# A change to a kernel

A Trainium2 kernel in Tile. Each change is traced through the code before it is run; then its result is given, and at the end why.

## The inputs

From the reference program:

~~~python
kernel_name = 'mk_sandwich_d2_jaxref_r8_b8f403'
~~~

The reference program's inputs, by name, type and shape:

~~~text
L0_attn_x: float32 [4, 1024, 128]
L0_attn_W_in: float32 [512, 128]
L0_attn_conv_w: float32 [256, 1, 3]
L0_attn_conv_b: float32 [256]
L0_attn_W_xproj: float32 [40, 256]
L0_attn_W_dt: float32 [256, 8]
L0_attn_b_dt: float32 [256]
L0_attn_A_log: float32 [256, 16]
L0_attn_D: float32 [256]
L0_attn_W_out: float32 [128, 256]
L0_ffn_gate_w: float32 [8, 128]
L0_ffn_W1: float32 [8, 128, 512]
L0_ffn_b1: float32 [8, 512]
L0_ffn_W2: float32 [8, 512, 128]
L0_ffn_b2: float32 [8, 128]
L0_ffn_sW1: float32 [128, 512]
L0_ffn_sb1: float32 [512]
L0_ffn_sW2: float32 [512, 128]
L0_ffn_sb2: float32 [128]
L1_attn_Wq: float32 [128, 512]
L1_attn_Wkv: float32 [128, 1024]
L1_attn_Wout: float32 [512, 128]
L1_attn_lambda_q1: float32 [32]
L1_attn_lambda_k1: float32 [32]
L1_attn_lambda_q2: float32 [32]
L1_attn_lambda_k2: float32 [32]
L1_attn_gamma: float32 [64]
L1_ffn_ln1_w: float32 [128]
L1_ffn_ln1_b: float32 [128]
L1_ffn_ln2_w: float32 [128]
L1_ffn_ln2_b: float32 [128]
L1_ffn_smha_sim: float32 [128, 8]
L1_ffn_smha_gates: float32 [8]
L1_ffn_q_proj: float32 [8, 128, 128]
L1_ffn_k_proj: float32 [8, 128, 128]
L1_ffn_v_proj: float32 [8, 128, 128]
L1_ffn_o_proj: float32 [8, 128, 128]
L1_ffn_moe_sim: float32 [128, 8]
L1_ffn_moe_gates: float32 [8]
L1_ffn_w1: float32 [8, 128, 128]
L1_ffn_w2: float32 [8, 128, 128]
~~~

## The kernel

This version passes the check below. Parts that the changes do not touch are left out, as marked.

~~~python
import math
from contextlib import ExitStack
import concourse.bass as bass
import concourse.tile as tile
from concourse import mybir
from concourse._compat import with_exitstack
from concourse.masks import make_causal_mask, make_identity
F32 = mybir.dt.float32
AF = mybir.ActivationFunctionType
ALU = mybir.AluOpType
AX = mybir.AxisListType
PSUM = bass.MemoryType.PSUM
DRAM = bass.MemoryType.DRAM
P = 128
B, T, C = 4, 1024, 128
NB = T // P
HALF = 512
# ... lines 18 to 20 left out
E, FF = 8, 512
NK = FF // P
H, HD = 8, 32
LAMBDA_INIT = 0.8 - 0.6 * math.exp(-0.3 * 1)
RMS_EPS = 1e-8
LAG = 3
QG = 2
V_CW, V_CB, V_BDT, V_D, V_A = 0, 3, 4, 5, 6
NV = V_A + NS
def bc(ap, shape):
    return ap.unsqueeze(len(shape) - 1).to_broadcast(shape)
@with_exitstack
def model_kernel(ctx: ExitStack, tc: tile.TileContext, a: dict, out: bass.AP):
    nc = tc.nc
    const = ctx.enter_context(tc.tile_pool(name="const", bufs=1))
    small = ctx.enter_context(tc.tile_pool(name="small", bufs=3))
    x_d = a["x"].rearrange("b (n p) c -> b p n c", p=P)
    out_d = out.rearrange("b (n p) c -> b p n c", p=P)
    xs = [const.tile([P, NB, C], F32, name=f"x{b}") for b in range(B)]
# ... lines 40 to 61 left out
    ident = const.tile([P, P], F32, name="ident")
    make_identity(nc, ident)
    eps = const.tile([P, 1], F32, name="eps")
    nc.vector.memset(eps, LN_EPS)
    before = const.tile([P, E, E], F32, name="before")
# ... lines 67 to 69 left out
    def ln_stats(src, n):
        st = small.tile([P, NB, 6], F32, name="ln_st")
        mv = small.tile([P, NB, 2], F32, name="ln_mv")
# ... lines 73 to 77 left out
        rs = small.tile([P, NB], F32, name="ln_rs")
        nc.vector.reciprocal(rs[:, 0:n], sd[:, 0:n])
        return mv, rs
    def layernorm(dst, src, n):
        mv, rs = ln_stats(src, n)
        for i in range(n):
            nc.vector.tensor_scalar(
                dst[:, i, :], src[:, i, :], mv[:, i, 0:1], rs[:, i : i + 1], ALU.subtract, ALU.mult
            )
    def add_layernorm(dst, src, n, pool):
        y = pool.tile([P, n, C], F32, name="ln_y")
        layernorm(y, src, n)
        nc.vector.tensor_tensor(dst, dst, y, ALU.add)
    def transpose_blocks(dst, src, n, pool, tag):
        for g in range(0, n, 4):
            ps = pool.tile([P, HALF], F32, name="tr_ps", tag=tag)
            m = min(4, n - g)
            for i in range(m):
                nc.tensor.transpose(ps[:, i * P : (i + 1) * P], src[:, g + i, :], ident)
            nc.scalar.copy(dst[:, g * P : (g + m) * P], ps[:, 0 : m * P])
# ... lines 98 to 122 left out
    f1 = tc.alloc_tile_pool(name="f1", bufs=1, side="right")
    f2 = tc.alloc_tile_pool(name="f2", bufs=2, side="right")
    with ExitStack() as ph:
        ps = ph.enter_context(tc.tile_pool(name="l0_ps", bufs=2, space=PSUM))
        ps_y = ph.enter_context(tc.tile_pool(name="m_psy", bufs=1, space=PSUM))
        ps_h = ph.enter_context(tc.tile_pool(name="f_psh", bufs=2, space=PSUM))
        ps_e = ph.enter_context(tc.tile_pool(name="f_pse", bufs=1, space=PSUM))
        ps_s = ph.enter_context(tc.tile_pool(name="m_pss", bufs=1, space=PSUM))
# ... lines 131 to 136 left out
        def mamba(p1, p2, p3):
            xnTs = {}
            def front(b, h):
                if h == 0:
                    xn = p1.tile([P, NB, C], F32, name="m_xn")
# ... lines 142 to 145 left out
                    transpose_blocks(xnTs[b][:, 1 : T + 1], xn, NB, ps, "l0")
                xnT, t0 = xnTs[b], h * HALF
                uc = p2.tile([P, 2, HALF], F32, name="m_uc")
                zs = p2.tile([P, 2, HALF], F32, name="m_zs")
                for j in range(2):
                    pp = ps.tile([P, HALF], F32, name="m_pp", tag="l0")
                    for k in range(3):
                        nc.tensor.matmul(
                            pp, w_u[:, k, j * P : (j + 1) * P], xnT[:, t0 + k : t0 + k + HALF], start=k == 0, stop=k == 2
                        )
                    pin(nc.scalar.activation(uc[:, j, :], pp, AF.Silu, bias=vec[:, j, V_CB : V_CB + 1]))
                for j in range(2):
                    pp = ps.tile([P, HALF], F32, name="m_pp", tag="l0")
                    nc.tensor.matmul(
                        pp, w_in[:, DE + j * P : DE + (j + 1) * P], xnT[:, t0 + 1 : t0 + 1 + HALF], start=True, stop=True
                    )
                    pin(nc.scalar.activation(zs[:, j, :], pp, AF.Silu))
                proj = p2.tile([NPROJ, HALF], F32, name="m_proj")
                pp = ps.tile([P, HALF], F32, name="m_pp", tag="l0")
                for j in range(2):
                    nc.tensor.matmul(pp[0:NPROJ, :], w_x[:, j, :], uc[:, j, :], start=j == 0, stop=j == 1)
                nc.scalar.copy(proj, pp[0:NPROJ, :])
                bc_d = dr.tile([NPROJ, HALF], F32, name="m_bcd")
                nc.sync.dma_start(bc_d, proj)
                delta = p2.tile([P, 2, HALF], F32, name="m_delta")
                du = p2.tile([P, 2, HALF], F32, name="m_du")
# ... lines 172 to 174 left out
                for j in range(2):
                    bdt = vec[:, j, V_BDT : V_BDT + 1]
                    pp = ps.tile([P, HALF], F32, name="m_pp", tag="l0")
                    nc.tensor.matmul(pp, w_dt[:, j * P : (j + 1) * P], proj[0:DTR, :], start=True, stop=True)
                    nc.scalar.activation(ex[:, j, :], pp, AF.Abs, bias=bdt)
                    nc.vector.tensor_scalar(delta[:, j, :], pp, bdt, 0.0, ALU.add, ALU.max)
                pin(nc.scalar.activation(ex, ex, AF.Exp, scale=-1.0))
                pin(nc.scalar.activation(lg, ex, AF.Ln, bias=1.0))
                nc.gpsimd.tensor_scalar(ro, ex, 1.0, -1.0, ALU.add, ALU.add)
                nc.gpsimd.tensor_tensor(ex, ex, ro, ALU.subtract)
                nc.vector.tensor_tensor(delta, delta, lg, ALU.add)
                nc.vector.tensor_tensor(delta, delta, ex, ALU.add)
                nc.vector.tensor_tensor(du, delta, uc, ALU.mult)
                return uc, zs, bc_d, delta, du
            ready = front(0, 0)
            yield 30
            for g in range(2 * B):
                b, h = g // 2, g % 2
                uc, zs, bc_d, delta, du = ready
                if h == 0:
                    state = p2.tile([P, 2, NS], F32, name="m_state")
                y_ps = [ps_y.tile([P, HALF], F32, name=f"m_y{j}") for j in range(2)]
                for n in range(NS):
# ... lines 198 to 201 left out
                    for j in range(2):
                        da = p3.tile([P, HALF], F32, name="m_da", bufs=6)
                        pin(nc.scalar.activation(da, delta[:, j, :], AF.Exp, scale=neg_a[:, j, n : n + 1]))
                        hb = p3.tile([P, HALF], F32, name="m_hb", bufs=6)
                        nc.gpsimd.tensor_tensor(hb, du[:, j, :], bt, ALU.mult)
                        hh = ps_s.tile([P, HALF], F32, name="m_hh")
                        nc.vector.tensor_tensor_scan(
                            hh, da, hb, 0.0 if h == 0 else state[:, j, n : n + 1], ALU.mult, ALU.add
                        )
                        if h == 0:
                            nc.vector.tensor_copy(state[:, j, n : n + 1], hh[:, HALF - 1 : HALF])
                        nc.vector.tensor_tensor(hb, hh, ct, ALU.mult)
                        nc.tensor.matmul(y_ps[j], ident, hb, start=n == 0, stop=n == NS - 1)
                    yield 5.2
                    if n == NS - 7 and g + 1 < 2 * B:
                        ready = front((g + 1) // 2, (g + 1) % 2)
                        yield 8
                y = uc
                for j in range(2):
                    nc.vector.scalar_tensor_tensor(
                        y[:, j, :], uc[:, j, :], vec[:, j, V_D : V_D + 1], y_ps[j], ALU.mult, ALU.add
                    )
                nc.vector.tensor_tensor(y, y, zs, ALU.mult)
                po = ps.tile([P, 4, C], F32, name="m_po", tag="l0")
# ... lines 226 to 232 stand in the diff
            xn = f2.tile([P, 4, C], F32, name="f_xn")
            layernorm(xn, xh, 4)
            xnT = f2.tile([P, HALF], F32, name="f_xnT")
            transpose_blocks(xnT, xn, 4, ps, "l0")
            lg = ps.tile([P, 4, E], F32, name="f_lg", tag="l0")
            for i in range(4):
                nc.tensor.matmul(lg[:, i, :], xnT[:, i * P : (i + 1) * P], gate_w, start=True, stop=True)
            mx = f1.tile([P, 4], F32, name="f_mx")
            nc.vector.tensor_reduce(mx, lg, AX.X, ALU.max)
            pr = f1.tile([P, 4, E], F32, name="f_pr")
            nc.vector.tensor_tensor(pr, lg, bc(mx, [P, 4, E]), ALU.subtract)
            pin(nc.scalar.activation(pr, pr, AF.Exp))
            s2 = f1.tile([P, 4, E], F32, name="f_s2")
            top2(s2, pr, 4, f1)
            nc.vector.tensor_tensor(pr, pr, s2, ALU.mult)
            comb = f1.tile([P, 4, E + 1], F32, name="f_comb")
            nc.vector.memset(comb[:, :, E : E + 1], 1.0)
            normalized(comb[:, :, 0:E], pr, 4, f1)
            combT = f2.tile([E + 1, HALF], F32, name="f_combT")
            tp = ps.tile([P, HALF], F32, name="f_ct", tag="l0")
            for i in range(4):
                nc.tensor.transpose(tp[0 : E + 1, i * P : (i + 1) * P], comb[:, i, :], ident)
            nc.scalar.copy(combT, tp[0 : E + 1, :])
            cb_d = dr.tile([E, HALF], F32, name="f_cbd")
            nc.sync.dma_start(cb_d, combT[0:E, :])
            yield 10
            def up(e):
                ht = f2.tile([P, NK, HALF], F32, name="f_ht")
                for k in range(NK):
                    hp = ps_h.tile([P, HALF], F32, name="f_hp")
                    nc.tensor.matmul(hp, w1[:, e, k * P : (k + 1) * P], xnT, start=True, stop=True)
                    i = e * NK + k
                    pin(nc.scalar.activation(ht[:, k, :], hp, AF.Gelu, bias=b1[:, i : i + 1]))
# ... lines 266 to 268 left out
            ht = up(E)
            for i, e in enumerate(order):
                nxt = up(order[i + 1]) if e < E - 1 or e == E else None
                yp = ps_e.tile([P, HALF], F32, name="f_yp")
                if e == E:
                    nc.tensor.matmul(yp, b2, combT, start=True, stop=False)
                for k in range(NK):
                    nc.tensor.matmul(yp, w2[:, e, k, :], ht[:, k, :], start=k == 0 and e < E, stop=k == NK - 1)
                if e == E:
                    nc.scalar.copy(acc, yp)
                else:
                    cb = f2.tile([P, HALF], F32, name="f_cb")
                    nc.sync.dma_start(cb, cb_d[e, :].partition_broadcast(P))
                    nc.vector.tensor_tensor(cb, yp, cb, ALU.mult)
                    nc.gpsimd.tensor_tensor(acc, acc, cb, ALU.add)
                ht = nxt
                yield 10
# ... lines 286 to 292 stand in the diff
                if running is None and ready:
                    running = experts(*ready.pop(0))
                    at_f = max(at_f, at_m)
                if running is not None and at_f <= at_m:
                    took = next(running, None)
                    if took is None:
                        running = None
                    else:
                        at_f += took
                    continue
                took = next(m, "end")
                if took == "end":
                    break
                if took is None:
                    ready.append(halves.pop(0))
                else:
                    at_m += took
            return running, ready
        halves = [(b, h) for b in range(B) for h in range(2)]
# ... lines 312 to 316 left out
        wb = ctx.enter_context(tc.tile_pool(name="wb", bufs=1, reuse_waits="tile"))
        w_q = load(wb, "w_q", [P, 2 * H * HD], a["w_q"], nc.sync)
        w_kv = load(wb, "w_kv", [P, 4 * H * HD], a["w_kv"], nc.sync)
        w_out = load(wb, "w_out", [P, 4, C], a["w_out"].rearrange("(k p) c -> p k c", p=P), nc.sync)
        lams = load(wb, "lams", [P, 4, HD], a["lams"].partition_broadcast(P).rearrange("p (k d) -> p k d", k=4), nc.sync)
        gam = load(wb, "gam", [P, 1], a["gam"].unsqueeze(1), nc.sync)
        lnw = load(wb, "lnw", [P, 4, C], a["lnw"].partition_broadcast(P).rearrange("p (k d) -> p k d", k=4), nc.sync)
        sims = load(wb, "sims", [P, 2 * E], a["sims"], nc.sync)
        gates = load(wb, "gates", [P, 2 * E], a["gates"].partition_broadcast(P), nc.sync)
        ew = {}
        for nm in ("q_proj", "k_proj", "v_proj", "o_proj", "e_w1", "e_w2"):
            ew[nm] = load(wb, nm, [P, E, P], a[nm].rearrange("e c h -> c e h"), nc.sync)
        for _ in running or ():
            pass
        for bh in ready:
            for _ in experts(*bh):
                pass
    f2.release()
    f1.release()
    wa.release()
    with ExitStack() as ph:
        p1 = ph.enter_context(tc.tile_pool(name="d1", bufs=1))
        p2 = ph.enter_context(tc.tile_pool(name="d2", bufs=2))
# ... lines 340 to 345 stand in the diff
        nc.vector.tensor_reduce(le, lm, AX.X, ALU.add)
        nc.scalar.activation(le, le, AF.Exp)
        nlam = p1.tile([P, 1], F32, name="d_nlam")
        nc.vector.tensor_tensor(nlam, le[:, 1:2], le[:, 0:1], ALU.subtract)
# ... lines 350 to 386 stand in the diff
                                g = slice((2 * s + c) * HD, (2 * s + c + 1) * HD)
                                if nm == "q":
# ... lines 389 to 517 stand in the diff
        ps = ph.enter_context(tc.tile_pool(name="r_ps", bufs=3, space=PSUM))
        ps_y = ph.enter_context(tc.tile_pool(name="r_psy", bufs=1, space=PSUM))
        ps_2 = ph.enter_context(tc.tile_pool(name="r_ps2", bufs=2, space=PSUM))
        causal = p1.tile([P, P], F32, name="causal")
        make_causal_mask(nc, causal, mask_val=-3.0e38)
        ones = p1.tile([P, P], F32, name="ones")
        nc.vector.memset(ones, 1.0)
        sq = p1.tile([P, 2 * E], F32, name="r_sq")
        nc.vector.tensor_tensor(sq, sims, sims, ALU.mult)
        cs = ps.tile([P, 2 * E], F32, name="r_cs", tag="rps")
        nc.tensor.matmul(cs, ones, sq, start=True, stop=True)
        nc.scalar.activation(sq, cs, AF.Sqrt)
        nc.vector.tensor_scalar_max(sq, sq, 1e-12)
        rq = p1.tile([P, 2 * E], F32, name="r_rq")
        nc.vector.reciprocal(rq, sq)
        simn = p1.tile([P, 2 * E], F32, name="r_simn")
        nc.vector.tensor_tensor(simn, sims, rq, ALU.mult)
        nc.scalar.activation(gates, gates, AF.Sigmoid)
        sel4 = p1.tile([P, E, P], F32, name="sel4")
        for g in range(4):
            rows = slice(g * 32, (g + 1) * 32)
            nc.vector.tensor_copy(sel4[rows, :, :], bc(ident[rows, g * 32 : g * 32 + E], [32, E, P]))
        def spread_rows(w, nm, bufs):
            wT = p1.tile([P, T], F32, name=nm, bufs=bufs)
            for g in range(2):
                tp = ps.tile([P, HALF], F32, name="r_tw", tag="rps")
                for i in range(4):
                    nc.tensor.transpose(tp[:, i * P : (i + 1) * P], w[:, g * 4 + i, :, :].rearrange("p a c -> p (a c)"), ident)
                nc.scalar.copy(wT[:, g * HALF : (g + 1) * HALF], tp)
            return wT
        def spread(wT, e, h):
            out = ps_2.tile([P, 2, HALF], F32, name="r_bp", tag="rps2")
            for j in range(2):
                g = (e % 4 + j) * 32
                nc.tensor.matmul(
                    out[:, j, :],
                    sel4[g : g + 32, e + j, :],
                    wT[g : g + 32, h * HALF : (h + 1) * HALF],
                    start=True,
                    stop=True,
                )
            return out
        def weighted(src, wT, h, nm):
            ts = [p1.tile([P, 4, HALF], F32, name=nm, bufs=2) for _ in range(2)]
            for e in range(0, E, 2):
                bp = spread(wT, e, h)
                nc.vector.tensor_tensor(
                    ts[e // 4][:, e % 4 : e % 4 + 2, :], bp, src.unsqueeze(1).to_broadcast([P, 2, HALF]), ALU.mult
                )
            return ts
        def affine(t, k):
            for o, op in ((0, ALU.mult), (1, ALU.add)):
                w = lnw[:, k + o, :].unsqueeze(1).to_broadcast([P, NB, C])
                nc.vector.tensor_tensor(t, t, w, op)
        def gating(rw, nT, n, k):
            sq = p2.tile([P, NB, C], F32, name="g_sq", tag="r_pt")
            nc.scalar.activation(sq, n, AF.Square)
            nn = p1.tile([P, NB], F32, name="g_nn")
            nc.vector.tensor_reduce(nn, sq, AX.X, ALU.add)
            nc.scalar.activation(nn, nn, AF.Sqrt)
            nc.vector.tensor_scalar_max(nn, nn, 1e-12)
            rn = p1.tile([P, NB], F32, name="g_rn")
            nc.vector.reciprocal(rn, nn)
            lp = ps.tile([P, NB, E], F32, name="g_lp", tag="rps")
# ... lines 582 to 584 left out
            nc.vector.tensor_tensor(l, lp, bc(rn, [P, NB, E]), ALU.mult)
            nc.vector.tensor_tensor(l, l, gates[:, k * E : (k + 1) * E].unsqueeze(1).to_broadcast([P, NB, E]), ALU.subtract)
# ... lines 587 to 589 left out
            nc.vector.tensor_reduce(no, on, AX.X, ALU.max)
# ... lines 591 to 593 left out
            nc.vector.tensor_tensor(t2, t2, bc(no, [P, NB, E]), ALU.mult)
            nc.vector.tensor_tensor(on, on, t2, ALU.max)
            nc.vector.tensor_scalar_max(l, l, 0.0)
            nc.scalar.activation(l, l, AF.Exp)
# ... lines 598 to 604 left out
        def batch(b):
# ... lines 606 to 617 left out
            wT = spread_rows(rw, "r_wT", 2)
            yield 11
            qkv = {nm: p1.tile([P, T], F32, name=f"r_{nm}", bufs=1 if nm == "v_proj" else 2) for nm in ("q_proj", "k_proj", "v_proj")}
            for h in range(2):
                cols = slice(h * HALF, (h + 1) * HALF)
                ns = weighted(nT[:, cols], wT, h, "r_ns")
                yield 3
                for nm in ("q_proj", "k_proj", "v_proj"):
                    pp = ps.tile([P, HALF], F32, name="r_pp", tag="rps")
                    for e in range(E):
                        nc.tensor.matmul(pp, ew[nm][:, e, :], ns[e // 4][:, e % 4, :], start=e == 0, stop=e == E - 1)
                    nc.scalar.copy(qkv[nm][:, cols], pp)
                    yield 7
            q, k = qkv["q_proj"], qkv["k_proj"]
            v = p1.tile([P, NB * P], F32, name="r_v", bufs=2)
            transpose_blocks(v, qkv["v_proj"].rearrange("p (n c) -> p n c", c=P), NB, ps, "rps")
            yield 2
            hs = xin
            se = p1.tile([P, NB], F32, name="r_se")
            ri = p1.tile([P, NB], F32, name="r_ri")
            for h in range(2):
                pT = p1.tile([P, NB, 4, P], F32, name="r_pT")
                for qb in range(h * 4, h * 4 + 4):
                    nk = (qb + 1) * P
                    sp = ps_2.tile([P, T], F32, name="r_sp", tag="rps2")
                    for c in range(0, nk, HALF):
                        cols = slice(c, min(c + HALF, nk))
                        nc.tensor.matmul(sp[:, cols], q[:, qb * P : nk], k[:, cols], start=True, stop=True)
                    nc.vector.tensor_tensor(sp[:, qb * P : nk], sp[:, qb * P : nk], causal, ALU.add)
                    m = small.tile([P, 1], F32, name="r_m")
                    nc.vector.tensor_reduce(m, sp[:, 0:nk], AX.X, ALU.max)
                    nc.vector.tensor_scalar_mul(m, m, -SC)
                    pt = p2.tile([P, T], F32, name="r_pt")
                    nc.scalar.activation(pt[:, 0:nk], sp[:, 0:nk], AF.Exp, bias=m, scale=SC, accum_out=se[:, qb : qb + 1])
                    tp = ps_2.tile([P, NB, P], F32, name="r_tp", tag="rps2")
                    for kb in range(qb + 1):
                        nc.tensor.transpose(tp[:, kb, :], pt[:, kb * P : (kb + 1) * P], ident)
                    nc.scalar.copy(pT[:, 0 : qb + 1, qb - h * 4, :], tp[:, 0 : qb + 1, :])
                    yield 3 + qb * 0.5
                op = ps.tile([P, 4, P], F32, name="r_op", tag="rps")
                for kb in range(h * 4 + 4):
                    lo = max(0, kb - h * 4)
                    nc.tensor.matmul(
                        op[:, lo:, :], v[:, kb * P : (kb + 1) * P], pT[:, kb, lo:, :], start=kb == 0, stop=kb == h * 4 + 3
                    )
                oT = p1.tile([P, HALF], F32, name="r_oT", tag="r_half")
                nc.scalar.copy(oT, op.rearrange("p a c -> p (a c)"))
                nc.vector.reciprocal(ri[:, h * 4 : h * 4 + 4], se[:, h * 4 : h * 4 + 4])
                yield 5
                as_ = weighted(oT, wT, h, "r_as")
                yield 3
                for i in range(4):
                    po = ps.tile([P, C], F32, name="r_po", tag="rps")
                    for e in range(E):
                        nc.tensor.matmul(po, as_[e // 4][:, e % 4, i * P : (i + 1) * P], ew["o_proj"][:, e, :], start=e == 0, stop=e == E - 1)
                    n = h * 4 + i
                    nc.vector.scalar_tensor_tensor(hs[:, n, :], po, ri[:, n : n + 1], xin[:, n, :], ALU.mult, ALU.add)
                    yield 2.5
            n2 = p1.tile([P, NB, C], F32, name="r_n", bufs=2)
            layernorm(n2, hs, NB)
            affine(n2, 2)
            yield 6
            nT = p1.tile([P, T], F32, name="r_nT", bufs=2)
            transpose_blocks(nT, n2, NB, ps, "rps")
            yield 3
            gating(rw, nT, n2, 1)
            wT = spread_rows(rw, "r_wT2", 1)
            yield 11
            for h in range(2):
                cols = slice(h * HALF, (h + 1) * HALF)
                yp = ps_y.tile([P, HALF], F32, name="r_yp")
                def up(e):
                    it = p2.tile([P, 2, HALF], F32, name="r_it")
                    for j in range(2):
                        ip = ps.tile([P, HALF], F32, name="r_ip", tag="rps")
                        nc.tensor.matmul(ip, ew["e_w1"][:, e + j, :], nT[:, cols], start=True, stop=True)
                        nc.scalar.activation(it[:, j, :], ip, AF.Gelu)
                    nc.vector.tensor_tensor(it, it, spread(wT, e, h), ALU.mult)
                    return it
                it = up(0)
                for e in range(0, E, 2):
                    nxt = up(e + 2) if e < E - 2 else None
                    for j in range(2):
                        nc.tensor.matmul(yp, ew["e_w2"][:, e + j, :], it[:, j, :], start=e + j == 0, stop=e + j == E - 1)
                    it = nxt
                    yield 4
                yT = p1.tile([P, 4, P], F32, name="r_yT", tag="r_half")
                nc.vector.tensor_copy(yT.rearrange("p a c -> p (a c)"), yp)
                tp = ps.tile([P, 4, C], F32, name="r_tp2", tag="rps")
                for i in range(4):
# ... lines 708 to 714 stand in the diff
        waiting = list(range(B))
        streams = [[0.0, batch(waiting.pop(0))], [float(LEAD), batch(waiting.pop(0))]]
        while streams:
            st = min(streams, key=lambda x: x[0])
            took = next(st[1], None)
            if took is not None:
                st[0] += took
            elif waiting:
                st[1] = batch(waiting.pop(0))
            else:
                streams.remove(st)
def kernel(**inputs):
    import numpy as np
    import concourse.bacc as bacc
    from concourse.bass_utils import run_bass_kernel_spmd as run
    def L0(n):
# ... lines 731 to 735 left out
    arrays = {
        "x": L0("attn_x"),
        "w_in": L0("attn_W_in").T,
# ... lines 739 to 748 left out
        "conv": L0("attn_conv_w")[:, 0, :].T.reshape(-1),
        "w_x": np.concatenate([w_x[nb:], w_x[:nb]], axis=0).T,
        "w_dt": L0("attn_W_dt").T,
        "w_o": L0("attn_W_out").T,
        "gate_w": L0("ffn_gate_w").T,
        "w1": L0("ffn_W1"),
        "sw1": L0("ffn_sW1"),
        "b1": np.concatenate([L0("ffn_b1"), L0("ffn_sb1")[None]], axis=0).reshape(-1, P).T,
# ... lines 757 to 760 left out
        "w_kv": L1("attn_Wkv"),
        "w_out": L1("attn_Wout"),
# ... lines 763 to 780 left out
    res = nc.dram_tensor("out_dram", (B, T, C), F32, kind="ExternalOutput").ap()
# ... lines 782 to 785 left out
~~~

## The check

Each version is built for the chip and then run in the instruction-level simulator with its race detector on. The run must end, and the outputs must be finite and agree with the reference within bounds. A version can fail by a data race, a semaphore race, a deadlock, NaN or inf, wrong values, a read of memory that it has not written, or a refusal by the build. The simulator fills memory that was never written with NaN and refuses most reads of bytes that still belong to an earlier tile. Tile gives a tile its slot at its first write; tiles of one tag take their slots in the order in which the code first writes them, while other ready work may be reordered; a deadlock over slots is found when the kernel is built.

## Change 1, to the kernel above

~~~diff
--- before.py
+++ after.py
@@ -226,7 +226,7 @@
                 for i in range(4):
                     for j in range(2):
                         nc.tensor.matmul(po[:, i, :], y[:, j, i * P : (i + 1) * P], w_o[:, j, :], start=j == 0, stop=j == 1)
-                add_layernorm(xs[b][:, h * 4 : h * 4 + 4, :], po, 4, small)
+                add_layernorm(xs[b][:, h * 4 : h * 4 + 4, :], po, 4, p1)
                 yield None
         def experts(b, h):
             xh = xs[b][:, h * 4 : h * 4 + 4, :]
@@ -286,7 +286,7 @@
             tp = ps.tile([P, 4, C], F32, name="f_tp", tag="l0")
             for i in range(4):
                 nc.tensor.transpose(tp[:, i, :], acc[:, i * P : (i + 1) * P], ident)
-            add_layernorm(xh, tp, 4, small)
+            add_layernorm(xh, tp, 4, f1)
         def side_by_side(m):
             ready, running, at_m, at_f = [], None, 0.0, 0.0
             while True:
@@ -340,6 +340,16 @@
         dr = ph.enter_context(tc.tile_pool(name="d_dram", bufs=2, space=DRAM))
         ps_s = ph.enter_context(tc.tile_pool(name="d_pss", bufs=3, space=PSUM))
         ps_v = ph.enter_context(tc.tile_pool(name="d_psv", bufs=2, space=PSUM))
+        mvs = p1.tile([P, B * NB, 2], F32, name="d_mvs")
+        for b in range(B):
+            st = p2.tile([P, NB, 6], F32, name="d_st")
+            for i in range(NB):
+                nc.vector.bn_stats(st[:, i, :], xs[b][:, i, :])
+                nc.vector.bn_aggr(mvs[:, b * NB + i, :], st[:, i, :])
+        rss = p1.tile([P, B * NB], F32, name="d_rss")
+        for part in (slice(0, (B - 1) * NB), slice((B - 1) * NB, B * NB)):
+            nc.scalar.activation(rss[:, part], mvs[:, part, 1], AF.Sqrt, bias=eps)
+            nc.vector.reciprocal(rss[:, part], rss[:, part])
         lm = p1.tile([P, 2, HD], F32, name="d_lm")
         nc.vector.tensor_tensor(lm, lams[:, 0:4:2, :], lams[:, 1:4:2, :], ALU.mult)
         le = p1.tile([P, 2], F32, name="d_le")
@@ -350,37 +360,47 @@
         nc.vector.tensor_scalar_add(nlam, nlam, -LAMBDA_INIT)
         for k in range(4):
             nc.vector.tensor_scalar(w_out[:, k, :], w_out[:, k, :], gam, 1.0 - LAMBDA_INIT, ALU.mult, ALU.mult)
-        for b in range(B):
-            xn = p1.tile([P, NB, C], F32, name="d_xn")
-            layernorm(xn, xs[b], NB)
-            xnT = p1.tile([P, T], F32, name="d_xnT")
-            transpose_blocks(xnT, xn, NB, ps_v, "dpv")
-            v = p1.tile([P, NB, 2 * H * HD], F32, name="d_v")
-            for i in range(NB):
-                pp = ps_v.tile([P, HALF], F32, name="d_pp", tag="dpv")
-                nc.tensor.matmul(pp, xnT[:, i * P : (i + 1) * P], w_kv[:, 2 * H * HD :], start=True, stop=True)
-                nc.scalar.copy(v[:, i, :], pp)
-            oT = p1.tile([P, 4, T], F32, name="d_oT")
-            ses = p1.tile([P, NB, H, 2], F32, name="d_ses", bufs=2)
-            qk = {}
-            def queries_keys(hp):
+        sum2 = p1.tile([P, 16, 2], F32, name="d_sum2")
+        nc.vector.memset(sum2, 0.0)
+        for a in range(2):
+            nc.vector.memset(sum2[a * 64 : (a + 1) * 64, :, a : a + 1], 1.0)
+        sel2 = p1.tile([P, 2, 64], F32, name="d_sel2")
+        for g in range(4):
+            rows = slice(g * 32, (g + 1) * 32)
+            nc.vector.tensor_copy(sel2[rows, :, :], bc(ident[rows, g * 32 : g * 32 + 2], [32, 2, 64]))
+        class Batch:
+            def __init__(self, b):
+                self.b, self.qk, self.v, self.oT = b, {}, {}, {}
+                self.ses = p2.tile([P, NB, H, 2], F32, name="d_ses")
+            def front(self):
+                xn = p1.tile([P, NB, C], F32, name="d_w")
+                for i in range(NB):
+                    n = self.b * NB + i
+                    nc.vector.tensor_scalar(
+                        xn[:, i, :], xs[self.b][:, i, :], mvs[:, n, 0:1], rss[:, n : n + 1], ALU.subtract, ALU.mult
+                    )
+                self.xnT = p1.tile([P, T], F32, name="d_xnT")
+                for g in range(2):
+                    def turn(ps, g=g):
+                        for i in range(4):
+                            nc.tensor.transpose(ps[:, i * P : (i + 1) * P], xn[:, g * 4 + i, :], ident)
+                    yield turn, lambda ps, g=g: nc.scalar.copy(self.xnT[:, g * HALF : (g + 1) * HALF], ps)
+            def heads(self, hp):
                 for a in range(2):
                     q = p2.tile([P, T], F32, name="d_q", bufs=4)
                     k = p2.tile([P, HALF], F32, name="d_k", bufs=4)
-                    qk[2 * hp + a] = q, k
+                    self.qk[2 * hp + a] = q, k
                 for w, sc, nm in ((w_q, HD**-0.5, "q"), (w_kv, 1.0, "k")):
-                    st = p2.tile([P, T], F32, name=f"d_{nm}s", bufs=1)
+                    st = p1.tile([P, T], F32, name="d_qks")
                     for c in range(2):
                         cols = slice(c * HALF, (c + 1) * HALF)
-                        pp = ps_v.tile([P, HALF], F32, name="d_pp", tag="dpv")
-                        nc.tensor.matmul(pp, w[:, hp * P : (hp + 1) * P], xnT[:, cols], start=True, stop=True)
-                        nc.vector.tensor_scalar_mul(st[:, cols], pp, sc)
-                        if c == 0:
-                            yield
+                        def project(ps):
+                            nc.tensor.matmul(ps, w[:, hp * P : (hp + 1) * P], self.xnT[:, cols], start=True, stop=True)
+                        yield project, lambda ps: nc.scalar.activation(st[:, cols], ps, AF.Copy, scale=sc)
                     fl = dr.tile([P, T], F32, name=f"d_{nm}f")
                     nc.sync.dma_start(fl, st)
                     for a in range(2):
-                        q, k = qk[2 * hp + a]
+                        q, k = self.qk[2 * hp + a]
                         for s in range(2):
                             src = slice((2 * a + s) * HD, (2 * a + s + 1) * HD)
                             for c in range(2):
@@ -389,129 +409,241 @@
                                     nc.sync.dma_start(q[g, :], fl[src, :])
                                 else:
                                     nc.sync.dma_start(k[g, :], fl[src, c * HALF : (c + 1) * HALF])
-                    yield
-            class Unit:
-                def __init__(self, h, qb, wT):
-                    self.h, self.qb, self.wT = h, qb, wT
-                    self.sp, self.pe = [], []
-                    self.se = ses[:, qb, h, :]
-                def products(self):
-                    q, k = qk[self.h]
-                    for s in range(2):
-                        sp = ps_s.tile([P, T], F32, name="d_sp")
-                        for c in range(2):
-                            g = slice((2 * s + c) * HD, (2 * s + c + 1) * HD)
+                v = self.v[hp] = p2.tile([P, NB, P], F32, name="d_v")
+                for g in range(2):
+                    def project(ps):
+                        for i in range(4):
+                            t0 = (g * 4 + i) * P
                             nc.tensor.matmul(
-                                sp[:, c * HALF : (c + 1) * HALF],
-                                q[g, self.qb * P : (self.qb + 1) * P],
-                                k[g, :],
+                                ps[:, i * P : (i + 1) * P],
+                                self.xnT[:, t0 : t0 + P],
+                                w_kv[:, 2 * H * HD + hp * P : 2 * H * HD + (hp + 1) * P],
                                 start=True,
                                 stop=True,
                             )
-                        self.sp.append(sp)
-                def exponents(self, s):
-                    m = small.tile([P, 1], F32, name="d_m", bufs=6)
-                    nc.vector.tensor_reduce(m, self.sp[s], AX.X, ALU.max, negate=True)
-                    pt = p2.tile([P, T], F32, name=f"d_pt{s}", tag=f"d_pt{s}", bufs=LAG + 2 - s)
-                    nc.scalar.activation(pt, self.sp[s], AF.Exp, bias=m, accum_out=self.se[:, s : s + 1])
-                    self.pe.append(pt)
-                def factor(self):
-                    self.cf = small.tile([P, 1], F32, name="d_cf", bufs=6)
-                    nc.vector.reciprocal(self.cf, self.se[:, 1:2])
-                    nc.vector.tensor_scalar(self.cf, self.cf, self.se[:, 0:1], nlam, ALU.mult, ALU.mult)
-                def combined(self):
-                    p, p_2 = self.pe
-                    if self.h % 2 == 0:
-                        nc.gpsimd.tensor_scalar_mul(p_2, p_2, self.cf)
-                        nc.gpsimd.tensor_tensor(p, p, p_2, ALU.add)
-                    else:
-                        nc.vector.scalar_tensor_tensor(p, p_2, self.cf, p, ALU.mult, ALU.add)
-                def turned(self, c):
-                    a, qi = self.h % 2, self.qb % QG
-                    tp = ps_v.tile([P, 4, P], F32, name="d_tp", tag="dpv")
-                    for i in range(4):
-                        kb = c * 4 + i
-                        nc.tensor.transpose(tp[:, i, :], self.pe[0][:, kb * P : (kb + 1) * P], ident)
-                    nc.scalar.copy(self.wT[c][:, :, a, qi * P : (qi + 1) * P], tp)
-                def values(self, c):
-                    hp, g = self.h // 2, self.qb // QG
-                    op = ps_v.tile([P, QG * P], F32, name="d_op", tag="dpv")
-                    for i in range(4):
-                        for a in range(2):
-                            h = 2 * hp + a
+                    yield project, lambda ps: nc.scalar.copy(v[:, g * 4 : g * 4 + 4, :].rearrange("p n c -> p (n c)"), ps)
+            def tail(self):
+                sp = p1.tile([P, NB * 4, 16, 2], F32, name="d_sp1")
+                s1 = self.ses[:, :, :, 0].rearrange("p n (j a) -> p (n j) a", a=2)
+                nc.vector.tensor_copy(sp, s1.unsqueeze(2).to_broadcast([P, NB * 4, 16, 2]))
+                sT = p1.tile([P, T], F32, name="d_sT")
+                rn = p1.tile([P, T], F32, name="d_rn")
+                def squares(sq, h, js):
+                    for j in js:
+                        nc.scalar.activation(sq[:, j, :], self.oT[j][:, h * HALF : (h + 1) * HALF], AF.Square)
+                sq = p1.tile([P, 4, HALF], F32, name="d_w")
+                for h in range(2):
+                    cols = slice(h * HALF, (h + 1) * HALF)
+                    def turn(ps):
+                        for i in range(4):
+                            blk = sp[:, (h * 4 + i) * 4 : (h * 4 + i + 1) * 4, :, :]
+                            nc.tensor.transpose(ps[:, i * P : (i + 1) * P], blk.rearrange("p j r a -> p (j r a)"), ident)
+                    yield turn, lambda ps: nc.scalar.activation(sT[:, cols], ps, AF.Copy, scale=RMS_EPS)
+                    squares(sq, 0, (2 * h, 2 * h + 1))
+                for h in range(2):
+                    cols = slice(h * HALF, (h + 1) * HALF)
+                    def sums(ps):
+                        for j in range(4):
                             nc.tensor.matmul(
-                                op[a * 64 : (a + 1) * 64, :],
-                                v[:, c * 4 + i, h * 64 : (h + 1) * 64],
-                                self.wT[c][:, i, a, :],
-                                start=i == 0,
-                                stop=i == 3,
+                                ps[j * 32 : (j + 1) * 32, :],
+                                sum2.rearrange("p r a -> p (r a)"),
+                                sq[:, j, :],
+                                start=True,
+                                stop=True,
                             )
-                    dst = oT[:, hp, g * QG * P : (g + 1) * QG * P]
-                    if c == 0:
-                        nc.vector.tensor_copy(dst, op)
-                    else:
-                        nc.vector.tensor_tensor(dst, dst, op, ALU.add)
-            for _ in queries_keys(0):
-                pass
-            with tc.manual_schedule():
-                units, last = [], H * NB - 1
-                prep = iter(())
-                for n in range(H * NB + LAG + QG + 1):
-                    if n <= last:
-                        hp, g, qi, a = n // (2 * NB), n // (2 * QG), n // 2 % QG, n % 2
-                        if n % (2 * NB) == 0 and hp < H // 2 - 1:
-                            prep = queries_keys(hp + 1)
-                        if n % (2 * QG) == 0:
-                            wT = [p2.tile([P, 4, 2, QG * P], F32, name=f"d_wT{c}") for c in range(2)]
-                        u = Unit(2 * hp + a, g * QG % NB + qi, wT)
-                        units.append(u)
+                    yield sums, lambda ps: nc.scalar.copy(rn[:, cols], ps)
+                    if h == 0:
+                        sq = p1.tile([P, 4, HALF], F32, name="d_w")
+                        squares(sq, 1, (0, 1))
+                        yield None
+                        squares(sq, 1, (2, 3))
+                nc.scalar.activation(rn, rn, AF.Sqrt, scale=1.0 / (2 * HD))
+                nc.gpsimd.tensor_tensor(rn, rn, sT, ALU.add)
+                yield None
+                nc.vector.reciprocal(rn, rn)
+                for h in range(2):
+                    cols = slice(h * HALF, (h + 1) * HALF)
+                    for j in range(4):
+                        rows = slice(j * 32, (j + 1) * 32)
+                        def spread(ps):
+                            nc.tensor.matmul(
+                                ps, sel2[rows, :, :].rearrange("k a c -> k (a c)"), rn[rows, cols], start=True, stop=True
+                            )
+                        yield spread, lambda ps: nc.vector.tensor_tensor(
+                            self.oT[j][:, cols], self.oT[j][:, cols], ps, ALU.mult
+                        )
+                pr = p1.tile([P, NB, C], F32, name="d_w")
+                mv = p1.tile([P, NB, 2], F32, name="d_mv")
+                st = p2.tile([P, NB, 6], F32, name="d_st")
+                for i in range(NB):
+                    def project(ps):
+                        for j in range(4):
+                            nc.tensor.matmul(
+                                ps[:, 0:C], self.oT[j][:, i * P : (i + 1) * P], w_out[:, j, :], start=j == 0, stop=j == 3
+                            )
+                    yield project, lambda ps: nc.scalar.copy(pr[:, i, :], ps[:, 0:C])
+                    nc.vector.bn_stats(st[:, i, :], pr[:, i, :])
+                    nc.vector.bn_aggr(mv[:, i, :], st[:, i, :])
+                rs = p1.tile([P, NB], F32, name="d_rs")
+                nc.scalar.activation(rs, mv[:, :, 1], AF.Sqrt, bias=eps)
+                yield None
+                nc.vector.reciprocal(rs, rs)
+                for g in range(2):
+                    for i in range(g * 4, g * 4 + 4):
+                        nc.vector.tensor_scalar(
+                            pr[:, i, :], pr[:, i, :], mv[:, i, 0:1], rs[:, i : i + 1], ALU.subtract, ALU.mult
+                        )
+                    yield None
+                nc.vector.tensor_tensor(xs[self.b], xs[self.b], pr, ALU.add)
+        class Unit:
+            def __init__(self, batch, h, qb, wT):
+                self.batch, self.h, self.qb, self.wT = batch, h, qb, wT
+                self.pe = [None, None]
+                self.se = batch.ses[:, qb, h, :]
+            def products(self):
+                q, k = self.batch.qk[self.h]
+                self.sp = [ps_s.tile([P, T], F32, name="d_sp") for _ in range(2)]
+                for s in (1, 0):
+                    for c in range(2):
+                        g = slice((2 * s + c) * HD, (2 * s + c + 1) * HD)
+                        nc.tensor.matmul(
+                            self.sp[s][:, c * HALF : (c + 1) * HALF],
+                            q[g, self.qb * P : (self.qb + 1) * P],
+                            k[g, :],
+                            start=True,
+                            stop=True,
+                        )
+            def maximum(self, s):
+                self.m = small.tile([P, 1], F32, name="d_m", bufs=6)
+                nc.vector.tensor_reduce(self.m, self.sp[s], AX.X, ALU.max, negate=True)
+            def exponents(self, s):
+                pt = self.pe[s] = p2.tile([P, T], F32, name=f"d_pt{s}", tag=f"d_pt{s}", bufs=LAG + 2 - 2 * s)
+                nc.scalar.activation(pt, self.sp[s], AF.Exp, bias=self.m, accum_out=self.se[:, s : s + 1])
+            def factor(self):
+                self.cf = small.tile([P, 1], F32, name="d_cf", bufs=6)
+                nc.vector.reciprocal(self.cf, self.se[:, 1:2])
+                nc.vector.tensor_scalar(self.cf, self.cf, self.se[:, 0:1], nlam, ALU.mult, ALU.mult)
+            def combined(self):
+                p, p_2 = self.pe
+                if self.h % 2 == 0:
+                    nc.gpsimd.tensor_tensor(p_2, p_2, self.cf.to_broadcast([P, T]), ALU.mult)
+                    nc.gpsimd.tensor_tensor(p, p, p_2, ALU.add)
+                else:
+                    nc.vector.scalar_tensor_tensor(p, p_2, self.cf, p, ALU.mult, ALU.add)
+            def turned(self, c):
+                a, qi = self.h % 2, self.qb % QG
+                tp = ps_v.tile([P, 4, P], F32, name="d_tp", tag="dpv")
+                for i in range(4):
+                    kb = c * 4 + i
+                    nc.tensor.transpose(tp[:, i, :], self.pe[0][:, kb * P : (kb + 1) * P], ident)
+                nc.scalar.copy(self.wT[c][:, :, a, qi * P : (qi + 1) * P], tp)
+            def values(self, c):
+                hp, g = self.h // 2, self.qb // QG
+                op = ps_v.tile([P, QG * P], F32, name="d_op", tag="dpv")
+                for i in range(4):
+                    for a in range(2):
+                        nc.tensor.matmul(
+                            op[a * 64 : (a + 1) * 64, :],
+                            self.batch.v[hp][:, c * 4 + i, a * 64 : (a + 1) * 64],
+                            self.wT[c][:, i, a, :],
+                            start=i == 0,
+                            stop=i == 3,
+                        )
+                if hp not in self.batch.oT:
+                    self.batch.oT[hp] = p2.tile([P, T], F32, name="d_oT", bufs=6)
+                dst = self.batch.oT[hp][:, g * QG * P : (g + 1) * QG * P]
+                if c == 0:
+                    nc.vector.tensor_copy(dst, op)
+                else:
+                    nc.vector.tensor_tensor(dst, dst, op, ALU.add)
+        def begin(*steps):
+            for st in steps:
+                both = next(st, "end")
+                if both != "end":
+                    break
+            if both in (None, "end"):
+                return lambda: None
+            ps = ps_v.tile([P, HALF], F32, name="d_x", tag="dpv")
+            both[0](ps)
+            return lambda: both[1](ps)
+        def chain(*gens):
+            for g in gens:
+                yield from g
+        BU = H * NB
+        PU = 2 * NB
+        batches = [Batch(0)]
+        for both in chain(batches[0].front(), batches[0].heads(0)):
+            ps = ps_v.tile([P, HALF], F32, name="d_x", tag="dpv")
+            both[0](ps)
+            both[1](ps)
+        with tc.manual_schedule():
+            units, last = [], B * BU - 1
+            prep = tail = iter(())
+            for n in range(last + LAG + QG + 2):
+                bi, r = n // BU, n % BU
+                u, old = None, units[n - 1] if 0 <= n - 1 <= last else None
+                if n <= last:
+                    hp, g, qi, a = r // PU, r // (2 * QG), r // 2 % QG, r % 2
+                    batch = batches[bi]
+                    if r % PU == 0:
+                        if hp < H // 2 - 1:
+                            prep = batch.heads(hp + 1)
+                        elif bi < B - 1:
+                            batches.append(Batch(bi + 1))
+                            prep = chain(batches[-1].front(), batches[-1].heads(0))
+                    if n % (2 * QG) == 0:
+                        wT = [p2.tile([P, 4, 2, QG * P], F32, name=f"d_wT{c}") for c in range(2)]
+                    u = Unit(batch, 2 * hp + a, g * QG % NB + qi, wT)
+                    units.append(u)
+                if bi > 0 and r == LAG + QG + 3:
+                    tail = batches[bi - 1].tail()
+                took = lambda: None
+                if n % 2 == 0:
+                    if u:
                         u.products()
+                        took = begin(prep, tail)
+                    took()
+                    if u:
+                        u.maximum(0)
+                    if old:
+                        old.factor()
+                    if 0 <= n - LAG <= last:
+                        units[n - LAG].turned(0)
+                    if u:
                         u.exponents(0)
-                    if 0 <= n - 1 <= last:
-                        units[n - 1].factor()
-                    if n <= last:
-                        next(prep, None)
+                        u.maximum(1)
+                    if 0 <= n - LAG <= last:
+                        units[n - LAG].turned(1)
+                    if u:
+                        u.exponents(1)
+                    if old:
+                        old.combined()
+                else:
+                    took = begin(tail)
+                    if u:
+                        u.products()
+                    took()
+                    if u:
+                        u.maximum(0)
+                        u.exponents(0)
+                    if old:
+                        old.factor()
+                        old.combined()
                     for c in range(2):
                         m = n - LAG - 1 - c * QG
                         if 0 <= m <= last and m % (2 * QG) == 2 * QG - 1:
                             units[m].values(c)
                     if 0 <= n - LAG <= last:
+                        units[n - LAG].turned(1)
                         units[n - LAG].turned(0)
-                        units[n - LAG].turned(1)
-                    if 0 <= n - 1 <= last:
-                        units[n - 1].combined()
-                    if n <= last:
+                    if u:
+                        u.maximum(1)
                         u.exponents(1)
-            r1 = p1.tile([P, NB, H], F32, name="d_r1")
-            nc.vector.reciprocal(r1, ses[:, :, :, 0])
-            at = v.rearrange("p n (h d) -> p n h d", h=H)
-            ss = p1.tile([P, NB, H], F32, name="d_ss")
-            for i in range(NB):
-                tp = ps_v.tile([P, H, 2 * HD], F32, name="d_tp2", tag="dpv")
-                for j in range(4):
-                    nc.tensor.transpose(tp[:, 2 * j : 2 * j + 2, :].rearrange("p a c -> p (a c)"), oT[:, j, i * P : (i + 1) * P], ident)
-                nc.vector.tensor_tensor(at[:, i, :, :], tp, bc(r1[:, i, :], [P, H, 2 * HD]), ALU.mult)
-                sq = p2.tile([P, H, 2 * HD], F32, name="d_sq", tag="d_pt1", bufs=LAG + 1)
-                nc.scalar.activation(sq, at[:, i, :, :], AF.Square)
-                nc.vector.tensor_reduce(ss[:, i, :], sq, AX.X, ALU.add)
-            nc.scalar.activation(ss, ss, AF.Sqrt, scale=1.0 / (2 * HD))
-            nc.vector.tensor_scalar_add(ss, ss, RMS_EPS)
-            rn = p1.tile([P, NB, H], F32, name="d_rn")
-            nc.vector.reciprocal(rn, ss)
-            aT = oT
-            for i in range(NB):
-                nc.vector.tensor_tensor(at[:, i, :, :], at[:, i, :, :], bc(rn[:, i, :], [P, H, 2 * HD]), ALU.mult)
-                tp = ps_v.tile([P, 4, P], F32, name="d_tp3", tag="dpv")
-                for j in range(4):
-                    nc.tensor.transpose(tp[:, j, :], at[:, i, 2 * j : 2 * j + 2, :].rearrange("p a c -> p (a c)"), ident)
-                nc.scalar.copy(aT[:, :, i * P : (i + 1) * P], tp)
-            for g in range(2):
-                po = ps_v.tile([P, 4, C], F32, name="d_po", tag="dpv")
-                for i in range(4):
-                    t0 = (g * 4 + i) * P
-                    for j in range(4):
-                        nc.tensor.matmul(po[:, i, :], aT[:, j, t0 : t0 + P], w_out[:, j, :], start=j == 0, stop=j == 3)
-                add_layernorm(xs[b][:, g * 4 : g * 4 + 4, :], po, 4, small)
+        for both in batches[-1].tail():
+            if both:
+                ps = ps_v.tile([P, HALF], F32, name="d_x", tag="dpv")
+                both[0](ps)
+                both[1](ps)
     with ExitStack() as ph:
         p1 = ph.enter_context(tc.tile_pool(name="r1", bufs=1))
         p2 = ph.enter_context(tc.tile_pool(name="r2", bufs=2))
@@ -708,7 +840,7 @@
                     nc.tensor.transpose(tp[:, i, :], yT[:, i, :], ident)
                 blk = slice(h * 4, h * 4 + 4)
                 nc.vector.tensor_tensor(hs[:, blk, :], hs[:, blk, :], tp, ALU.add)
-                add_layernorm(xs[b][:, blk, :], hs[:, blk, :], 4, small)
+                add_layernorm(xs[b][:, blk, :], hs[:, blk, :], 4, p1)
                 nc.sync.dma_start(out_d[b, :, blk, :], xs[b][:, blk, :])
                 yield 4
         LEAD = 60
~~~

### Trace

1. Hunks, in order.
 - Hunks 1, 2 and the last: `add_layernorm` takes `ln_y` from `p1`/`f1`/`p1` instead of `small`.
 - Hunk 3: statistics of all `xs` up front, into `mvs`, `rss` (p1) and `d_st` (p2).
 - Hunk 4: selectors `sum2` and `sel2`; class `Batch` with `front`, `heads` and `tail` as generators; tags `d_w`, `d_xnT`, `d_qks` at one slot, `d_v` at two.
 - Hunk 5: `tail` tiles `d_sp1`, `d_sT`, `d_rn`, `d_w`, `d_mv`, `d_rs`; `Unit` reworked; `d_oT` with `bufs=6`; `d_pt1` at 3 slots; `begin`; one loop over all `B * BU` = 256 units inside `tc.manual_schedule()`, PSUM tag `dpv` shared by all helpers.

2. `ln_y` moves. In `add_layernorm` the tile is written by `layernorm` and read by the following add, so one slot in p1 or f1 only serializes. Its slot's next user comes later in code order. Closed.

3. Are the late-bound names in the yielded lambdas (`cols`, `st`, `i`, `j`) stale when used? `begin` runs `both[0](ps)` at once and `took()` runs in the same iteration, before the generator is resumed. The bindings are current. The front-end loop outside the schedule does the same. Closed. The loop variable `a` hides the argument dict, but the printed loads `a["w_q"]` and the rest come earlier.

4. Selector layout. `d_sp1` block columns are (j, r, a), so after the transpose row j*32+2r+a holds the sum of head 2j+a. `sums` writes `ps[j * 32 : (j + 1) * 32, :]` with 32 columns (r a), the same rows. `sel2[rows]` takes `ident[rows, g*32 : g*32+2]`, so output partition a*64+c reads row j*32+a. The layouts agree. Output starts 0/32/64/96 are the positions that the Trainium skill (TensorE page) allows for column tiles.

5. PSUM: `d_sp` is [128, 1024] fp32, two banks, 3 slots = 6 banks; `dpv` has 2 slots of one bank. The total is 8 banks, which fits. `products` first writes tile 1, then tile 0; the slots wanted at unit n+1 belong to unit n, whose `exponents` calls stand earlier. Closed.

6. When do prep steps fall? `heads` yields 2 (q) + 2 (k) + 2 (v) = 6. `begin(prep, tail)` runs on even n only. With r = n % 64 and PU = 16, prep takes r = 0,2,4,6,8,10 in phase hp=0, 16..26 in hp=1, 32..42 in hp=2. In hp=3 `front` (2) plus `heads(0)` (6) fill 48..62. So evens left for the tail are 12,14; 28,30; 44,46.

7. When do tail steps fall? `tail` is set at r == LAG + QG + 3 = 8; r=8 goes to prep. Tail's yields: 2 turns, sums, None, sums, None (6 so far), 8 spreads (7–14), 8 projects (15–22), None, None, None (23–25), then the final add.
 Trips: r=9→1, 11→2, 12→3, 13→4, 14→5, 15→6, 17→7, 19→8, 21→9, 23→10, 25→11, 27→12, 28→13, 29→14, 30→15, 31→16, 33→17, 35→18, 37→19, 39→20, 41→21, 43→22, 44→23, 45→24, 46→25, 47→end.
 The tail thus ends before `front` of the following batch at r=48, so `d_w` is handed from `pr` to `xn` in order. `rn`, `sT` and `d_sp1` are used once per tail. Closed.

8. Other rotations. `d_v`: the new tile is first written at phase offset 8, and the tile two back was last read by `values(1)` at offset 5 (n = m+6 with m the last unit); closed. `d_wT`: group G is last read at 4G+9, and group G+2 is first written at 4G+11; closed. `d_pt0`: live for n..n+3 with 5 slots. `d_pt1`: read by `combined` one unit later, 3 slots. `d_ses`: the tail reads it by its first step, long before the third batch's first write. `d_xnT`: `heads(3)` finishes its reads at r=42, `front` writes at 48. All close.

9. Is `d_oT` with six slots enough? A tile is made by the first `values` of each head pair: `self.batch.oT[hp] = p2.tile(... bufs=6)`, written by `nc.vector.tensor_copy(dst, op)`. For c=0, n = m + LAG + 1 = m + 4, with m = 3, 19, 35, 51 inside the batch: r = 7, 23, 39, 55.
 Batch 0 takes tiles 0–3. Batch 1 takes tile 4 at r=7, tile 5 at r=23: six slots occupied. Tile 6 (batch 1, hp=2) is first written at r=39 and needs a slot of batch 0.

10. When are batch 0's tiles free? Every `project` reads `self.oT[j]` for all j in 0..3, at i = 0..7. By step 7, i=5 is step 20 at r=39, i=6 is step 21 at r=41, i=7 is step 22 at r=43. So all four old tiles are still to be read at r=41 and r=43, after the write of tile 6 in code order. No slot can be free at r=39.

11. Could reordering save it by delaying the copy of r=39 until the project of r=43? The copy is the only release of `op`, the `dpv` tile of `values(0)` for m=35, which holds one of the two `dpv` slots. At r=41, m = 41-3-1-2 = 35 for c=1: a second `op` tile is first written, and its reader `nc.vector.tensor_tensor(dst, dst, op, ALU.add)` needs the same `dst`, so it waits behind the copy. Now both `dpv` slots are held. The `d_x` tile for project i=7 comes later in the same tag, at r=43, and tiles of a tag are first written in code order. It finds no slot.
 The cycle: copy at r=39 → release of an old `d_oT` tile → project i=7 → `dpv` slot → evacuation of `op` → copy. It closes even with free reordering of other work. Under the in-order vector queue it closes sooner, since the copy also blocks every later maximum.

12. SBUF room. The printed d tiles come to about 149 KiB: q 16, k 8, v 8, oT 24, pt0 20, pt1 12, wT 32, p1 about 29. With `xs` at 16 KiB and the printed late weights at about 33 KiB this stays below the 208 KiB the skill's SBUF page gives; left-out constants prevent an exact total.

13. Weighing. Steps 3–8 close, and step 12 shows no overflow. Steps 9–11 find a cycle that is certain on any schedule: the seventh `d_oT` tile at unit 64+39 is requested before the readers of the first four have been issued, and `dpv` offers no way round. A cycle over slots is found at the build, before values matter. The forecast is a deadlock.

Verdict before the run: it deadlocks (chance of passing: 6 in 100).

### Result

The version deadlocked.

~~~text
DeadlockException: Deadlock detected!
Tile d_oT_10298 (needed by I-10299, InstTensorCopy from kernel.py::556) is waiting for a slot of tag 'd_oT' (without tag= or offset=, a tile's tag is its name) of pool 'd2' (bufs=6); all of that tag's slots are held by d_oT_6393, d_oT_7021, d_oT_7649, d_oT_8283, d_oT_8928, d_oT_9609.
Tile d_tp_10346 (needed by I-10347, InstMatmult from kernel.py::538) is waiting for a slot of tag 'dpv' of pool 'd_psv' (bufs=2); all of that tag's slots are held by d_op_10289, d_x_10335.
If the tiles on a line above must be live at the same time, raise bufs= for their tag or give some of them another tag.
  line 914, in kernel: with tile.TileContext(nc) as tc:
~~~

## Trying a fix

Steps 9 to 11 found this fault: d_oT_10298 is the seventh tile, written at r=39, and its six named holders are batch 0's four and batch 1's first two. Repair: a seventh slot; its 4 KiB comes from letting d_rn follow d_sp1, which dies earlier.

~~~diff
--- before.py
+++ after.py
@@ -428,5 +428,4 @@
                 nc.vector.tensor_copy(sp, s1.unsqueeze(2).to_broadcast([P, NB * 4, 16, 2]))
                 sT = p1.tile([P, T], F32, name="d_sT")
-                rn = p1.tile([P, T], F32, name="d_rn")
                 def squares(sq, h, js):
                     for j in js:
@@ -441,4 +440,5 @@
                     yield turn, lambda ps: nc.scalar.activation(sT[:, cols], ps, AF.Copy, scale=RMS_EPS)
                     squares(sq, 0, (2 * h, 2 * h + 1))
+                rn = p1.tile([P, T], F32, name="d_rn", tag="d_sp1")
                 for h in range(2):
                     cols = slice(h * HALF, (h + 1) * HALF)
@@ -551,5 +551,5 @@
                         )
                 if hp not in self.batch.oT:
-                    self.batch.oT[hp] = p2.tile([P, T], F32, name="d_oT", bufs=6)
+                    self.batch.oT[hp] = p2.tile([P, T], F32, name="d_oT", bufs=7)
                 dst = self.batch.oT[hp][:, g * QG * P : (g + 1) * QG * P]
                 if c == 0:
~~~

At r=39 four old and three new tiles are live, which is seven. The eighth is first written at r=55, after the last project at r=43. The transposes of d_sp1 end at r=11, before d_rn is first written at r=12, and d_rn is last read at r=29. The printed SBUF total stays as it was. The risks left are that total against left-out constants, and a later fault in the long schedule that the deadlock hid. Chance of passing: 77 in 100.

The patched version passed the check.

The run confirms that seven `d_oT` slots let the build finish and that the values agree; the patched version was not run on a chip. The patch cures the fault for the check and keeps every part of the change. It gives up separate room for `d_rn`, whose first write now waits for the last read of `d_sp1`. The need for the 4 KiB is not proven.

## Why change 1 failed

The rule that decides the case is one of lifetimes: a first write waits until a slot of its tag is free, and it deadlocks when every read that would free one waits, through a slot or a queue, for that same write. The message finds all six slots of `d_oT` held at the write of the seventh tile. While the deferred `tail` overlaps the next batch's head pairs, the tiles still to be read, counted with the new one, peak at seven.

Before the change, each batch had one `d_oT` tile and ran its epilogue after its unit loop, so no later batch's tile could be wanted while its reads were unissued.

On a chip. The build stops while the instructions are being ordered, so no program exists and nothing reaches a chip.

The trace in hindsight. Steps 9 and 10 decided it, and their counts hold. Step 11 closes the cycle at a later link than the run reached: "The `d_x` tile for project i=7 comes later" "It finds no slot". The printed `dpv` holders are a `d_op` and a `d_x`, and the waiter is a `d_tp`. Counting ids forward, they are `values(0)` at r = 39, then the value projection of `heads(3)` and `turned(0)` at r = 40, before the second `op` of r = 41. The `d_x` evacuation likely waits on the scalar queue behind `exponents(1)` of unit 103, whose `maximum(1)` stands behind the copy on vector. The remark that the vector queue closes the cycle "sooner" is the nearer account.

Step 5 says "the slots wanted at unit n+1 belong to unit n": with three slots and two tiles a unit, only one does. Step 12 puts the late weights at "about 33 KiB"; the printed ones sum to about 34.6, and its room total leaned on left-out constants. The patched version keeps the printed total unchanged, so its pass shows that this total fits. Step 1 lists `tail` and `d_v` under hunk 4, but the diff adds them in hunk 5. Step 8's offset 8 for the first write of `d_v` holds for `heads(1)` to `heads(3)`; behind `front` the write falls at offset 12, which is still after the last read at offset 5.

To carry over. When an epilogue is spread over the next batch's iterations, list the iteration of its last read of each rotating tile and of the first write of the tile that needs that slot. Where the write comes first, check whether those reads wait for the blocked writer, through a slot that it holds or through work behind it in its engine's queue.
